# TensorE attention pipeline: the probability-times-value products and one of the paired Q-projection products take a new place in the step schedule

A Trainium2 kernel in raw Bass, reviewed for correctness before it was run.

## The reference

~~~python
import numpy as np
import jax
import jax.numpy as jnp
def _softmax(x, axis=-1):
    return jax.nn.softmax(x, axis=axis)
def _gelu(x):
    return jax.nn.gelu(x, approximate=True)
def _silu(x):
    return jax.nn.silu(x)
def _sigmoid(x):
    return jax.nn.sigmoid(x)
def _layernorm(x, axis=-1, eps=1e-05):
    m = jnp.mean(x, axis=axis, keepdims=True)
    v = jnp.var(x, axis=axis, keepdims=True)
    return (x - m) / jnp.sqrt(v + eps)
def _scatter_add(tgt, idx, src, axis=0):
    return tgt.at[idx].add(src)
def _segment_sum(src, seg, n):
    return jax.ops.segment_sum(src, seg, n)
kernel_name = 'mk_decoder_preln_d1_seqx_r8_d7a0a1'
def setup_inputs(seed: int=0):
    np.random.seed(seed)
    _w = jnp.asarray
    def _rec_inputs():
        import jax
        import jax.numpy as jnp
        _rk = jax.random.key(seed)
        x = 7.22e-05 + 1 * jax.random.normal(jax.random.fold_in(_rk, 1), (8, 128, 512), jnp.float32)
        _lenS = 128 - jax.random.randint(jax.random.fold_in(_rk, 7), (8,), 0, max(1, 128 // 4) + 1, jnp.int32)
        _lenS2 = 128 - jax.random.randint(jax.random.fold_in(_rk, 8), (8,), 0, max(1, 128 // 4) + 1, jnp.int32)
        _ctx_4096P = jax.random.normal(jax.random.fold_in(_rk, 11), (8, 16, 512), jnp.float32)
        _ctx_4096c = jax.random.dirichlet(jax.random.fold_in(_rk, 511), 0.3 * jnp.ones((16,), jnp.float32), (8, 128))
        _ctx_4096t = jnp.einsum('bsk,bkd->bsd', _ctx_4096c, _ctx_4096P)
        _ctx_4096t = _ctx_4096t * jax.lax.rsqrt(jnp.mean(jnp.square(_ctx_4096t)) + 1e-12) * 0.953939
        ctx_4096 = 4.13588e-05 + 0.999923 * (_ctx_4096t + 0.3 * jax.random.normal(jax.random.fold_in(_rk, 611), (8, 128, 512), jnp.float32))
        _validS = jnp.arange(128)[None, :] < _lenS[:, None]
        _validS2 = jnp.arange(128)[None, :] < _lenS2[:, None]
        _causal = jnp.tril(jnp.ones((128, 128), dtype=bool))
        mask_BxSxS2_bk0 = jnp.logical_not(jnp.broadcast_to(_validS2[:, None, :], (8, 128, 128)))
        return (x, ctx_4096, mask_BxSxS2_bk0)
    x, ctx_4096, mask_BxSxS2_bk0 = _rec_inputs()
    def _L0_attn_setup():
        import jax, jax.numpy as jnp
        import numpy as np
        import math
        D_MODEL = 256
        D_STATE = 16
        EXPAND = 2
        D_INNER = D_MODEL * EXPAND
        DT_RANK = math.ceil(D_MODEL / 16)
        BATCH, SEQ_LEN = (2, 64)
        key = jax.random.key(seed)
        ks = jax.random.split(key, 6)
        x = jax.random.normal(ks[0], (BATCH, SEQ_LEN, D_INNER), dtype=jnp.float32)
        A_log = jnp.log(jax.random.uniform(ks[1], (D_INNER, D_STATE), minval=0.5, maxval=16.0, dtype=jnp.float32))
        D = jnp.ones((D_INNER,), dtype=jnp.float32)
        x_proj_w = 0.02 * jax.random.normal(ks[2], (DT_RANK + 2 * D_STATE, D_INNER), dtype=jnp.float32)
        dt_init_std = DT_RANK ** (-0.5)
        dt_proj_w = jax.random.uniform(ks[3], (D_INNER, DT_RANK), minval=-dt_init_std, maxval=dt_init_std, dtype=jnp.float32)
        dt = jnp.exp(jax.random.uniform(ks[4], (D_INNER,), dtype=jnp.float32) * (math.log(0.1) - math.log(0.001)) + math.log(0.001))
        dt = jnp.clip(dt, 0.0001, None)
        dt_proj_b = dt + jnp.log(-jnp.expm1(-dt))
        return {'x': x, 'A_log': A_log, 'D': D, 'x_proj_w': x_proj_w, 'dt_proj_w': dt_proj_w, 'dt_proj_b': dt_proj_b}
    _L0_attn_all = _L0_attn_setup()
    _L0_attn_in = {k: v for k, v in _L0_attn_all.items() if k in ('A_log', 'D', 'x_proj_w', 'dt_proj_w', 'dt_proj_b')}
    del _L0_attn_all
    def _L0_xattn_setup():
        import jax, jax.numpy as jnp
        import numpy as np
        B, LQ, LK, D, H, DH = (2, 128, 128, 512, 32, 128)
        EPS = 1e-05
        def _rmsnorm(x, weight):
            var = jnp.mean(jnp.square(x), axis=-1, keepdims=True)
            return x * jax.lax.rsqrt(var + EPS) * weight
        key = jax.random.key(seed)
        ks = jax.random.split(key, 8)
        scale = 0.02
        return {'hidden_states': jax.random.normal(ks[0], (B, LQ, D), jnp.float32), 'key_value_states': jax.random.normal(ks[1], (B, LK, D), jnp.float32), 'attention_mask': jax.random.randint(ks[2], (B, LQ, LK), 0, 2) > 0, 'position_bias': jax.random.normal(ks[3], (H, LQ, LK), jnp.float32), 'ln_weight': jnp.ones((D,), jnp.float32), 'w_q': jax.random.normal(ks[4], (H * DH, D), jnp.float32) * scale, 'w_k': jax.random.normal(ks[5], (H * DH, D), jnp.float32) * scale, 'w_v': jax.random.normal(ks[6], (H * DH, D), jnp.float32) * scale, 'w_out': jax.random.normal(ks[7], (D, H * DH), jnp.float32) * scale}
    _L0_xattn_all = _L0_xattn_setup()
    _L0_xattn_in = {k: v for k, v in _L0_xattn_all.items() if k in ('position_bias', 'ln_weight', 'w_q', 'w_k', 'w_v', 'w_out')}
    del _L0_xattn_all
    def _L0_ffn_setup():
        import jax, jax.numpy as jnp
        import numpy as np
        B_SZ, S, D_IN, D_OUT = (4, 512, 512, 512)
        E, R = (16, 16)
        key = jax.random.key(seed)
        ks = jax.random.split(key, 6)
        x = jax.random.normal(ks[0], (B_SZ, S, D_IN), dtype=jnp.float32)
        W = jax.random.normal(ks[1], (D_OUT, D_IN), dtype=jnp.float32) * (1.0 / np.sqrt(D_IN))
        b = jax.random.normal(ks[2], (D_OUT,), dtype=jnp.float32) * 0.01
        A = jax.random.normal(ks[3], (E, R, D_IN), dtype=jnp.float32) * (1.0 / np.sqrt(D_IN))
        Bw = jax.random.normal(ks[4], (E, D_OUT, R), dtype=jnp.float32) * (1.0 / np.sqrt(R))
        probs = jax.random.uniform(ks[5], (E,), dtype=jnp.float32)
        probs = probs / jnp.sum(probs)
        return {'x': x, 'W': W, 'b': b, 'A': A, 'B': Bw, 'probs': probs}
    _L0_ffn_all = _L0_ffn_setup()
    _L0_ffn_in = {k: v for k, v in _L0_ffn_all.items() if k in ('W', 'b', 'A', 'B', 'probs')}
    del _L0_ffn_all
    return {'x': x, 'ctx_4096': ctx_4096, 'mask_BxSxS2_bk0': mask_BxSxS2_bk0, 'L0_attn_A_log': _L0_attn_in['A_log'], 'L0_attn_D': _L0_attn_in['D'], 'L0_attn_x_proj_w': _L0_attn_in['x_proj_w'], 'L0_attn_dt_proj_w': _L0_attn_in['dt_proj_w'], 'L0_attn_dt_proj_b': _L0_attn_in['dt_proj_b'], 'L0_xattn_position_bias': _L0_xattn_in['position_bias'], 'L0_xattn_ln_weight': _L0_xattn_in['ln_weight'], 'L0_xattn_w_q': _L0_xattn_in['w_q'], 'L0_xattn_w_k': _L0_xattn_in['w_k'], 'L0_xattn_w_v': _L0_xattn_in['w_v'], 'L0_xattn_w_out': _L0_xattn_in['w_out'], 'L0_ffn_W': _L0_ffn_in['W'], 'L0_ffn_b': _L0_ffn_in['b'], 'L0_ffn_A': _L0_ffn_in['A'], 'L0_ffn_B': _L0_ffn_in['B'], 'L0_ffn_probs': _L0_ffn_in['probs']}
def reference(x, ctx_4096, mask_BxSxS2_bk0, L0_attn_A_log, L0_attn_D, L0_attn_x_proj_w, L0_attn_dt_proj_w, L0_attn_dt_proj_b, L0_xattn_position_bias, L0_xattn_ln_weight, L0_xattn_w_q, L0_xattn_w_k, L0_xattn_w_v, L0_xattn_w_out, L0_ffn_W, L0_ffn_b, L0_ffn_A, L0_ffn_B, L0_ffn_probs):
    import jax
    import jax.numpy as jnp
    def _L0_attn_ref(x, A_log, D, x_proj_w, dt_proj_w, dt_proj_b):
        import jax, jax.numpy as jnp
        import numpy as np
        import math
        D_MODEL = 256
        D_STATE = 16
        EXPAND = 2
        D_INNER = D_MODEL * EXPAND
        DT_RANK = math.ceil(D_MODEL / 16)
        BATCH, SEQ_LEN = (2, 64)
        A = -jnp.exp(A_log)
        xp = jnp.einsum('bld,rd->blr', x, x_proj_w)
        dt_in = xp[..., :DT_RANK]
        B = xp[..., DT_RANK:DT_RANK + D_STATE]
        C = xp[..., DT_RANK + D_STATE:]
        dt = jax.nn.softplus(jnp.einsum('blr,dr->bld', dt_in, dt_proj_w) + dt_proj_b)
        dA = jnp.exp(dt[..., None] * A)
        dBx = dt[..., None] * B[:, :, None, :] * x[..., None]
        def step(h, inp):
            dA_t, dBx_t, C_t = inp
            h = dA_t * h + dBx_t
            y = jnp.einsum('bdn,bn->bd', h, C_t)
            return (h, y)
        h0 = jnp.zeros((x.shape[0], D_INNER, D_STATE), dtype=x.dtype)
        _, ys = jax.lax.scan(step, h0, (jnp.moveaxis(dA, 1, 0), jnp.moveaxis(dBx, 1, 0), jnp.moveaxis(C, 1, 0)))
        y = jnp.moveaxis(ys, 0, 1) + D * x
        return y
    def _L0_xattn_ref(hidden_states, key_value_states, attention_mask, position_bias, ln_weight, w_q, w_k, w_v, w_out):
        import jax, jax.numpy as jnp
        import numpy as np
        B, LQ, LK, D, H, DH = (2, 128, 128, 512, 32, 128)
        EPS = 1e-05
        def _rmsnorm(x, weight):
            var = jnp.mean(jnp.square(x), axis=-1, keepdims=True)
            return x * jax.lax.rsqrt(var + EPS) * weight
        x = _rmsnorm(hidden_states, ln_weight)
        b, lq, _ = x.shape
        lk = key_value_states.shape[1]
        h_q = (x @ w_q.T).reshape(b, lq, H, DH)
        h_k = (key_value_states @ w_k.T).reshape(b, lk, H, DH)
        h_v = (key_value_states @ w_v.T).reshape(b, lk, H, DH)
        score = jnp.einsum('bqhd,bkhd->bhqk', h_q, h_k)
        score = score + position_bias[None]
        m = attention_mask[:, None]
        score = jnp.where(m, score, -jnp.inf)
        score = jax.nn.softmax(score, axis=-1)
        score = jnp.where(m, score, 0.0)
        attn = jnp.einsum('bhqk,bkhd->bqhd', score, h_v).reshape(b, lq, H * DH)
        out = attn @ w_out.T
        return hidden_states + out
    def _L0_ffn_ref(x, W, b, A, B, probs):
        import jax, jax.numpy as jnp
        import numpy as np
        B_SZ, S, D_IN, D_OUT = (4, 512, 512, 512)
        E, R = (16, 16)
        out = jnp.einsum('bsd,od->bso', x, W) + b
        h = jnp.einsum('bsd,erd->bser', x, A)
        contrib = jnp.einsum('bser,e,eor->bso', h, probs, B)
        return out + contrib
    x = x + _L0_attn_ref(_layernorm(x, axis=-1), L0_attn_A_log, L0_attn_D, L0_attn_x_proj_w, L0_attn_dt_proj_w, L0_attn_dt_proj_b)
    x = x + _L0_xattn_ref(_layernorm(x, axis=-1), ctx_4096, mask_BxSxS2_bk0, L0_xattn_position_bias, L0_xattn_ln_weight, L0_xattn_w_q, L0_xattn_w_k, L0_xattn_w_v, L0_xattn_w_out)
    x = x + _L0_ffn_ref(_layernorm(x, axis=-1), L0_ffn_W, L0_ffn_b, L0_ffn_A, L0_ffn_B, L0_ffn_probs)
    return x
_drawn_inputs = setup_inputs
def setup_inputs(seed=0):
    import zlib
    import numpy as np
    out = dict(_drawn_inputs(seed))
    spreads = {'L0_attn_D': (1.0, 0.2), 'L0_xattn_ln_weight': (1.0, 0.6)}
    factors = {'L0_attn_A_log': 5.424,
     'L0_attn_x_proj_w': 2.738,
     'L0_attn_dt_proj_w': 8.0,
     'L0_attn_dt_proj_b': 3.828,
     'L0_ffn_b': 29.916,
     'L0_ffn_probs': 3.138}
    for name, (base, spread) in spreads.items():
        noise = np.random.default_rng([zlib.crc32(name.encode()), seed]).standard_normal(out[name].shape)
        drawn = base * np.exp(spread * noise) if base else spread * noise
        out[name] = jnp.asarray(drawn.astype(out[name].dtype))
    for name, factor in factors.items():
        out[name] = (out[name] * factor).astype(out[name].dtype)
    return out
~~~

## The kernel before

This version passed the check below.

Parts that the change does not touch are left out, as marked.

~~~python
from contextlib import ExitStack
import concourse.bass as bass
from concourse import mybir
F32 = mybir.dt.float32
F32R = mybir.dt.float32r
BF16 = mybir.dt.bfloat16
U8 = mybir.dt.uint8
ALU = mybir.AluOpType
ACT = mybir.ActivationFunctionType
AX_X = mybir.AxisListType.X
P = 128
B = 8
S = 128
D = 512
C = D // P
T = B * S
H = 32
N = 16
R = 16
RX = R + 2 * N
G = 4
NG = H // G
HB = B // 2
HT = HB * S
KP = 2 * G
SUMS = KP + B
STEPS = 2 * H
TRI = 3
NSTEP = 2 * N
E = 16
ER = E * 16 // P
WARM = 40
B_AT = 2
ENTRY = 12
FIRST_PAIR = 5
PAIRS = H
HALF_T = HT // 2
W11, W12, W22, S1, S2, S3, S4 = range(7)
T1, T2, T3, T4 = range(4)
Y_AT = KP + 1
KZ = KP + 5
EARLY = 11
EPS = 1e-5
MASKED = -1e30
def slot(g, j):
# ... lines 46 to 49 left out
    if g >= 5:
        more += min(j + 1, HB) if g == 5 else HB
    if g >= 7 or g == 6 and j >= KP:
        more += min(j - KP + 1, C) if g == 6 else C
    return SUMS * g + j + more
XT = [slot(1, b) - 1 for b in range(HB)]
XP = slot(1, HB) - 1
DT = [slot(1, KP + c) - 1 for c in range(C)]
YT = [slot(5, b) - 1 for b in range(HB)]
ZT = [slot(6, KP + c) - 1 for c in range(C)]
LOOP_GROUPS = (2, 5)
HOOKS = (24, 26)
T_SUM, T_TR, T_XP, T_DT, T_EXP = 273, 45, 340, 85, 234
# ... lines 63 to 66 left out
EXP_AT = DT[-1] + 2
LOG_AT = next(s for s in range(slot(1, 0), slot(NG, 0)) if due(s) >= 11 * C - 2)
# ... lines 69 to 78 left out
def decoder_layer(nc, a):
    k_dram = nc.dram_tensor("k_scratch", (STEPS, P, HT), F32, kind="Internal").ap()
    v_dram = nc.dram_tensor("v_scratch", (STEPS, P, HT), F32, kind="Internal").ap()
    xp_dram = nc.dram_tensor("xp_scratch", (2, 2, N, HT), F32, kind="Internal").ap()
    p_dram = nc.dram_tensor("p_scratch", (2, 4, 32, 4, HT // 4), F32, kind="Internal").ap()
    v_dram_g = v_dram.rearrange("(q h) p x -> q p h x", h=G)
    with ExitStack() as whole:
        def sb(stack, name, shape, dt=F32, side="left"):
            return stack.enter_context(nc.sbuf_tensor(name, shape, dt, side=side))
        pair = range(2)
        acc = whole.enter_context(nc.psum_tensor("acc", [P, 4, 512], F32))
        misc = whole.enter_context(nc.psum_tensor("misc", [P, 4, 512], F32))
        psT, psQ, psY, psS = (acc[:, i, :] for i in range(4))
        psO = psT
        four = [psQ, psS, psY, psT]
        sumX, sumY = psQ[:, 0:HALF_T], psY[:, 0:HALF_T]
        b_ps = acc[:, 3]
        h_ps = misc[:, :, :].rearrange("p c t -> p (c t)")
# ... lines 97 to 190 left out
        def sem(name):
            return whole.enter_context(nc.semaphore(name))
# ... lines 193 to 233 left out
        wa_hi, wa_lo, wb_hi, wb_lo = sem("wa_hi"), sem("wa_lo"), sem("wb_hi"), sem("wb_lo")
        wc_hi, wc_lo = sem("wc_hi"), sem("wc_lo")
        p1_done, p2_done, p3_done, p4_done = (sem(f"p{i}_done") for i in range(1, 5))
        p5_done, p6_done, p7_done = (sem(f"p{i}_done") for i in range(5, 8))
        s1_done, u_sum, w_sum = sem("s1_done"), sem("u_sum"), sem("w_sum")
        c11_done, c12_done, c21_done, c22_done = sem("c11_done"), sem("c12_done"), sem("c21_done"), sem("c22_done")
        z_full, tz_one, tz_two, tz_raw = sem("z_full"), sem("tz_one"), sem("tz_two"), sem("tz_raw")
        tz_hi, tz_lo = sem("tz_hi"), sem("tz_lo")
# ... lines 242 to 263 left out
        def known(g):
            return isinstance(g, int)
        def runs(g):
            return not known(g) or 0 <= g < STEPS
        def plain(g):
            return known(g) and g < 2 * FIRST_PAIR
        def paired(i):
            return not known(i) or FIRST_PAIR <= i < PAIRS
        def count(i):
            return i - FIRST_PAIR + 1
        def wp_count(i, pp):
            return 16 * (i - FIRST_PAIR - (pp - FIRST_PAIR) % 2) + 32
        def in_count(g, p, n):
            return n * (g // 2 + 1) if known(g) else n // 2 * (g - p) + n
# ... lines 278 to 280 left out
        def _(sp):
# ... lines 282 to 348 left out
            def step(g, par, half, i):
                p, pp = par % 2, par // 2 % 2
                if plain(g + 2):
                    sp.wait_ge(wq_lo_done, g + 1)
                    load_wq(head(g + 2, half), p)
                if p and paired(i + 2):
                    if known(g) and i + 2 == FIRST_PAIR:
                        sp.wait_ge(sum_evac, slot(NG, 0))
                    if not known(g) or i >= FIRST_PAIR:
                        sp.wait_ge(wb_lo, count(i))
                    for k in range(2):
                        sp.dma_start(wp[pp][:, k], a["wq"][head(g + 3 + k, half)]).then_inc(wp_in[pp], 16)
                if runs(g) and runs(g + 1):
                    if not known(g) or g >= 1:
                        sp.wait_ge(sb_done, g)
                    load_kb(g + 1, head(g + 1, half), 1 - p)
                if runs(g - 1):
                    sp.wait_ge(turned, g)
                    sp.dma_start(p_dram[1 - p].rearrange("q j k x -> (q j) k x"),
                                 blocks[1 - p][:, :, :, :].rearrange("p k b i -> p k (b i)")).then_inc(blocks_out[1 - p], 16)
                if runs(g):
                    if not known(g) or g >= 2:
                        sp.wait_ge(pv_done, g - 1)
                    sp.dma_start(v_sb[p][:, :, :].rearrange("p b d -> p (b d)"), v_dram[g]).then_inc(v_in[p], 16)
                    if not known(g) or g >= 2:
                        sp.wait_ge(wo_lo_done, g - 1)
                    sp.dma_start(wo_raw[p][:], a["wo"][head(g, half)]).then_inc(wo_in[p], 16)
                if runs(g - 1):
                    sp.wait_ge(blocks_out[1 - p], in_count(g - 1, 1 - p, 16))
                    if not known(g) or g >= 3:
                        sp.wait_ge(pv_done, g - 2)
                    for k in range(4):
# ... lines 381 to 406 left out
        def _(pe):
# ... lines 408 to 454 left out
            def dt_proj(half, c, out):
                return pe.matmul(out, dtw[:, c * P:(c + 1) * P], xp_sb[0:R, half], start=True, stop=True)
            k_sum(0, 4)
            for b in range(HB):
# ... lines 459 to 462 left out
            x_proj(0, misc[:, 0]).then_inc(xp_ps, 1)
            k_sum(0, 6)
            pe.wait_ge(xp_evac, 1)
            for c in range(C):
                dt_proj(0, c, misc[:, c]).then_inc(dt_ps, 1)
            k_sum(0, 7)
            def k_group(g, js=range(KP)):
                pe.wait_ge(w_lo_done, 2 * g)
                for j in js:
                    k_sum(g, j)
            def v_group(g, bs=range(B)):
                pe.wait_ge(w_lo_done, 2 * g + 1)
                for b in bs:
                    v_sum(g, b)
            v_group(0)
            pe.wait_ge(w_lo_done, 2)
            for b in range(HB):
                pe.wait_ge(sum_evac, bank_free(XT[b]))
                x_transpose(HB + b, acc[:, bank_of(XT[b])]).then_inc(sum_done, 1)
                k_sum(1, b)
            pe.wait_ge(sum_evac, max(bank_free(XP), XT[-1] + 1))
            x_proj(1, acc[:, bank_of(XP)]).then_inc(sum_done, 1)
            k_group(1, range(HB, KP))
            pe.wait_ge(w_lo_done, 3)
            for c in range(C):
                pe.wait_ge(sum_evac, max(bank_free(DT[c]), XP + 1))
                dt_proj(1, c, acc[:, bank_of(DT[c])]).then_inc(sum_done, 1)
                v_sum(1, c)
            v_group(1, range(C, B))
            for g in range(*LOOP_GROUPS):
                k_group(g)
                v_group(g)
            def y_transpose(b, out):
                for c in range(C):
                    mm = pe.transpose(out[:, c * P:(c + 1) * P], y[:, b, c], ident[:])
                return mm
            def z_transpose(half, c, out):
                for b in range(HB):
                    if c == 0:
                        pe.wait_ge(zn_done, half * HB + b + 1)
                    mm = pe.transpose(out[:, b * S:(b + 1) * S], y_tok[:, half * HB + b, c * P:(c + 1) * P], ident[:])
                return mm
            pe.wait_ge(y_ready, N)
            pe.wait_ge(w_lo_done, 2 * 5)
            for b in range(HB):
                pe.wait_ge(sum_evac, bank_free(YT[b]))
                y_transpose(b, acc[:, bank_of(YT[b])]).then_inc(sum_done, 1)
                k_sum(5, b)
            k_group(5, range(HB, KP))
            v_group(5)
            k_group(6)
            pe.wait_ge(w_lo_done, 2 * 6 + 1)
            for c in range(C):
                pe.wait_ge(sum_evac, bank_free(ZT[c]))
                z_transpose(0, c, acc[:, bank_of(ZT[c])]).then_inc(sum_done, 1)
                v_sum(6, c)
            v_group(6, range(C, B))
            k_group(NG - 1)
            v_group(NG - 1, range(1))
            for b in range(HB):
                pe.wait_ge(y_ready, NSTEP + b)
                y_transpose(HB + b, misc[:, b]).then_inc(yt_ps, 1)
            v_group(NG - 1, range(1, KZ - KP))
            pe.wait_ge(yt_evac, HB)
            for c in range(C):
                z_transpose(1, c, misc[:, c]).then_inc(zt_ps, 1)
            pe.wait_ge(z_lo_done, 1)
            def z_of(half, kc, tok):
                part = slice(tok * HALF_T, (tok + 1) * HALF_T)
                ks = range(kc * C // 2, (kc + 1) * C // 2)
                return [z_hi[:, half, c, part] for c in ks], [z_lo[:, half, c, part] for c in ks]
            def t_of(half, t):
                return [tz[half][:, t, 0, c] for c in range(C // 2)], [tz[half][:, t, 1, c] for c in range(C // 2)]
            def product(out, t, pp, m_hi, m_lo, first):
                for c in range(C // 2):
                    hi, lo = wt_hi[pp][:, t, c], wt_lo[pp][:, t, c]
                    pe.matmul(out, hi, m_hi[c], start=first and c == 0, stop=False, skip_group_check=not first)
                    pe.matmul(out, hi, m_lo[c], start=False, stop=False, skip_group_check=not first)
                    mm = pe.matmul(out, lo, m_hi[c], start=False, stop=c == C // 2 - 1, skip_group_check=not first)
                return mm
            def weff_sum_of(c):
                if c == 0:
                    pe.wait_ge(eb_done, ER)
                    pe.wait_ge(c12_done, count(PAIRS - 1))
                else:
                    pe.wait_ge(weff_sum, c)
                for e in range(ER):
                    mm = pe.matmul(psQ, ea_sb[:, e, c * P:(c + 1) * P], eb_sb[:, e], start=(e == 0), stop=(e == ER - 1))
                mm.then_inc(weff_ps, 1)
            def f_input(half, *free):
                for c in range(C):
                    pe.wait_ge(*free[c])
                    out = misc[:, c] if half else four[c]
                    for b in range(HB):
                        if c == 0:
                            pe.wait_ge(ln3_done, half * HB + b + 1)
                        mm = pe.transpose(out[:, b * S:(b + 1) * S], xn[:, half * HB + b, c * P:(c + 1) * P], ident[:])
                    mm.then_inc(zf_ps, 1)
            def step(g, par, half, i):
                p, pp = par % 2, par // 2 % 2
                if known(g) and STEPS <= g <= STEPS + 1:
                    weff_sum_of(2 * (g - STEPS))
                if known(g) and g == STEPS + 2:
                    f_input(0, (weff_sum, C), (sb_done, STEPS), (c21_done, count(PAIRS - 1)), (ot_lo_done, STEPS))
                if plain(g):
                    pe.wait_ge(wq_lo_done, g + 1)
                    if g:
                        pe.wait_ge(q_evac, g)
                    else:
                        pe.wait_ge(sum_evac, slot(NG - 1, KZ))
                    for c in range(C):
                        mm = three(psQ, wq_hi[p][:, c], wq_lo[p][:, c], z_hi[:, half, c], z_lo[:, half, c],
                                   c == 0, c == C - 1)
                    mm.then_inc(q_done, 1)
                elif paired(i) and not p:
                    pe.wait_ge(wc_lo, count(i))
                    if not known(i) or i > FIRST_PAIR:
                        pe.wait_ge(c21_done, count(i) - 1)
                    product(sumY, S2, pp, *t_of(half, T2), True).then_inc(p6_done, 1)
                    pe.wait_ge(s1_done, count(i))
                    product(sumX, W12, pp, *z_of(half, 1, 0), False).then_inc(p2_done, 1)
                elif paired(i):
                    pe.wait_ge(u_sum, count(i))
                    product(sumY, S3, pp, *t_of(half, T3), False).then_inc(p7_done, 1)
                if runs(g - 1):
                    if plain(g - 1):
                        pe.wait_ge(q_evac, g)
                    elif p:
                        pe.wait_ge(c11_done, count(i))
                        pe.wait_ge(c12_done, count(i))
                    else:
                        pe.wait_ge(c21_done, count(i) - 1)
                    pe.wait_ge(kb_in[1 - p], in_count(g - 1, 1 - p, 32))
                    if not known(g) or g > 1:
                        pe.wait_ge(sb_done, g - 1)
                    else:
                        pe.wait_ge(dbx_done, NSTEP)
                    for b in range(HB):
                        mm = pe.matmul(psS[:, b * S:(b + 1) * S], q_sb[1 - p][:, b * S:(b + 1) * S],
                                       k_sb[1 - p][:, b * S:(b + 1) * S], start=True, stop=True)
                    mm.then_inc(s_done, 1)
                if paired(i) and not p:
                    pe.wait_ge(c11_done, count(i))
                    product(sumX, S1, pp, *t_of(half, T1), True).then_inc(p5_done, 1)
                if p and paired(i + 1):
                    of = (g + 1) // H if known(g) else half
                    if known(g) and i + 1 == FIRST_PAIR:
                        pe.wait_ge(q_evac, 2 * FIRST_PAIR)
                    else:
                        pe.wait_ge(c12_done, count(i))
                    if known(g) and g == H - 1:
                        pe.wait_ge(z_lo_done, 1 + C)
                        pe.wait_ge(tz_lo, 8)
                    pe.wait_ge(wa_lo, count(i) + 1)
                    product(sumX, W11, 1 - pp, *z_of(of, 0, 0), True).then_inc(p1_done, 1)
                if known(g) and STEPS <= g <= STEPS + 1:
                    weff_sum_of(2 * (g - STEPS) + 1)
                if runs(g - 3):
                    h = (g - 3) % H if known(g) else 1
                    q = 1 - p
                    if known(g) and g == 3:
                        pe.wait_ge(z_evac, C)
                    pe.wait_ge(ot_lo_done, g - 2)
                    pe.wait_ge(wo_lo_done, g - 2)
                    for b in range(HB):
                        tok = slice(b * S, (b + 1) * S)
                        if known(g) and g - 3 == H:
                            pe.wait_ge(*((o_copied, b + 1) if b < 2 else (x2_done, b - 1)))
                        mm = three(misc[:, b], ot_hi[q][:, tok], ot_lo[q][:, tok], wo_hi[q][:], wo_lo[q][:],
                                   h == 0, h == H - 1)
                    mm.then_inc(o_done, 1)
                if paired(i) and not p:
                    pe.wait_ge(w_sum, count(i))
                    product(sumX, S4, pp, *z_of(half, 1, 1), False).then_inc(p3_done, 1)
                elif paired(i):
                    pe.wait_ge(wb_lo, count(i))
                    pe.wait_ge(c22_done, count(i))
                    product(sumY, W22, pp, *t_of(half, T4), False).then_inc(p4_done, 1)
                if known(g) and g == 2:
                    v_sum(NG - 1, B - 1)
                if runs(g - 2):
                    pv(g - 2, p)
            def pv(h, p):
                pe.wait_ge(pt_in[p], in_count(h, p, 64))
                pe.wait_ge(v_in[p], in_count(h, p, 16))
                if known(h) and h == 0:
                    pe.wait_ge(sum_evac, slot(NG, 0) - 1)
                else:
                    pe.wait_ge(ot_lo_done, h)
                for b in range(HB):
                    mm = pe.matmul(psO[:, b * S:(b + 1) * S].rearrange("p (q i) -> p q i", q=4), v_sb[p][:, b],
                                   pt_sb[p][:, :, b], start=True, stop=True)
                mm.then_inc(pv_done, 1)
            def behind(g):
                if g == 0:
                    v_sum(NG - 1, KZ - KP)
                if g == 1:
                    v_sum(NG - 1, B - 2)
                if g == 2 * FIRST_PAIR - 1:
                    pe.wait_ge(tz_lo, 4)
            pipeline(pe, step, behind)
            for half in range(2):
                for b in range(half * HB, (half + 1) * HB):
                    if half:
                        pe.wait_ge(out_ready, b - HB + 1)
                    if b == HB - 1:
                        f_input(1, *((x2_done, 2 + c + 1) for c in range(C)))
                    tok = slice(b * S, (b + 1) * S)
                    for c in range(C):
                        if b == half * HB:
                            if not half:
                                pe.wait_ge(weff_lo_done, c + 1)
                            pe.wait_ge(zf_lo_done, C * half + c + 1)
                        mm = three(four[b % HB], zf_hi[:, c, tok], zf_lo[:, c, tok], weff_hi[:, c], weff_lo[:, c],
                                   c == 0, c == C - 1)
                    mm.then_inc(f_done, 1)
        @block.scalar
        def _(act):
            def of_half(half):
                return slice(half * HB, (half + 1) * HB)
            def split_w(m, hi):
                act.wait_ge(wraw_in, 16 * C * m)
                act.activation(hi[:], wraw[:], ACT.Copy).then_inc(w_hi_done, 1)
            def bank(s):
                act.wait_ge(sum_done, s + 1)
                return acc[:, bank_of(s)]
            def k_copy(g, j):
                if g or j >= 2:
                    act.wait_ge(k_stored[j % 2], 16 * (KP // 2 * g + j // 2))
                act.activation(kst[j % 2][:], bank(slot(g, j)), ACT.Copy).then_inc(sum_evac, 1)
            def v_copy(g, b):
                q = b // 2
                if g or q >= 2:
                    act.wait_ge(v_stored[q % 2], 16 * (2 * g + q // 2))
                act.activation(vst[q % 2][:, :, b % 2], bank(slot(g, KP + b)).rearrange("p (h d) -> p h d", d=P),
                               ACT.Copy).then_inc(sum_evac, 1)
            def xt_copy(b):
                act.wait_ge(xt_ps, b + 1)
                act.activation(y_tok[:, b], misc[:, b], ACT.Copy).then_inc(xt_evac, 1)
            def xp_store(half):
                act.dma_start(xp_dram[half].rearrange("a n t -> (a n) t"), xp_sb[R:RX, half]).then_inc(xp_stored, 16)
            def dA_exp(k, c):
                half, n = k // N, k % N
                if n == 0 and c == 0:
                    act.wait_ge(sp_done, half + 1)
                act.wait_ge(da_free, k + 1)
                act.activation(dA[k % 2][:, c, :, 1:S], dt_[:, half, c, :, 1:S],
                               ACT.Exp, scale=negA[:, c, n:n + 1]).then_inc(da_ready, 1)
            def load_bc(k):
                if k >= TRI:
                    act.wait_ge(prod_done, k - TRI + 1)
                    act.wait_ge(b_ready, k - TRI + 1)
                act.wait_ge(xp_stored, 16 * (k // N + 1))
                act.dma_start(bc[k % TRI][:], xp_dram[k // N, :, k % N].partition_broadcast(P)).then_inc(bc_in[k % TRI], 16)
            def b_copy(k):
                act.wait_ge(bc_in[k % TRI], 16 * (k // TRI + 1))
                if k:
                    act.wait_ge(dbx_done, k)
                act.activation(b_ps, bc[k % TRI][:, 0], ACT.Copy).then_inc(b_ready, 1)
            def softplus_1(kind, part):
                e = u[:, 1, 2 * part:2 * part + 2]
                if kind == "exp":
                    act.wait_ge(sum_evac, DT[-1] + 1)
                    act.activation(e, e, ACT.Exp, scale=-1.0).then_inc(sp_exp, 1)
                else:
                    act.wait_ge(sp_rest, 3)
                    act.activation(e, e, ACT.Ln, bias=1.0).then_inc(sp_log, 1)
            def y0_copy(half, cs):
                act.wait_ge(u_done, half + 1)
                for c in cs:
                    act.activation(y[:, of_half(half), c], y[:, of_half(half), c], ACT.Copy,
                                   scale=dskip[:, c:c + 1]).then_inc(y0_done, 1)
            def exps(done, upto):
                for e in range(done, upto):
                    k, c = e // C, e % C
                    dA_exp(k, c)
                    if c == 1 and TRI - 1 <= k < NSTEP - 1:
                        load_bc(k + 1)
                    if c == B_AT and k:
                        b_copy(k)
                    if c == C - 1:
                        if k == 15:
                            y0_copy(1, range(C))
                return max(done, upto)
            act.wait_ge(ident_done, 1)
            act.activation(anykey[:, 0:1], ident[:, 0:1], ACT.Exp)
            for c in range(C):
                act.wait_ge(ctx_in[c], 32)
                act.activation(wk_hi[:, c], wraw[:, c], ACT.Copy).then_inc(wk_hi_0, 1)
                act.activation(ctx_hi[:, c], ctx_raw[:, c], ACT.Copy).then_inc(ctx_hi_done, 1)
            act.dma_start(y_tok[:, HB:B], a["x"][HB:B].rearrange("b t d -> t b d")).then_inc(x_in[1], 16)
            act.dma_start(maskraw[:], a["mask"].rearrange("b q k -> q b k")).then_inc(params_in, 16)
            for j in range(2):
                k_copy(0, j)
            for b in range(HB):
                xt_copy(b)
            for j in range(2, 5):
# ... lines 760 to 821 left out
            def split_wq(g, p):
                act.wait_ge(wq_in[p], in_count(g, p, 16))
                if not known(g) or g > 1:
                    act.wait_ge(q_done, g - 1)
                act.activation(wq_hi[p][:], wq_raw[p][:], ACT.Copy).then_inc(wq_hi_done, 1)
# ... lines 827 to 868 left out
            def split_wo(g, p):
                act.wait_ge(wo_in[p], in_count(g, p, 16))
                if not known(g) or g > 1:
                    act.wait_ge(o_done, g - 1)
                act.activation(wo_hi[p][:], wo_raw[p][:], ACT.Copy).then_inc(wo_hi_done, 1)
            def step(g, par, half, i):
                p, pp = par % 2, par // 2 % 2
                if plain(g + 1):
                    split_wq(g + 1, 1 - p)
                if plain(g):
                    act.wait_ge(q_done, g + 1)
                    if g > 1:
                        act.wait_ge(s_done, g - 1)
                    act.activation(q_sb[p][:], psQ, ACT.Copy).then_inc(q_evac, 1)
                elif paired(i) and not p:
                    act.wait_ge(p2_done, count(i))
                    act.wait_ge(s_done, g - 1)
                    act.activation(q_sb[0][:, 0:HALF_T], sumX, ACT.Copy).then_inc(c11_done, 1)
                if paired(i + 1) and not p:
                    act.wait_ge(wp_in[1 - pp], wp_count(i + 1, 1 - pp))
                    if not known(i) or i - 1 >= FIRST_PAIR:
                        act.wait_ge(p4_done, count(i) - 1)
                    act.activation(wt_hi[1 - pp][:, W11:W12 + 1], wp[1 - pp][:, 0], ACT.Copy).then_inc(wa_hi, 1)
                    act.activation(wt_hi[1 - pp][:, W22], wp[1 - pp][:, 1, C // 2:C], ACT.Copy).then_inc(wb_hi, 1)
                elif paired(i + 1):
                    act.wait_ge(ws_done, count(i) + 1)
                    act.activation(wt_hi[1 - pp][:, S1:S4 + 1], ws[:], ACT.Copy).then_inc(wc_hi, 1)
                if runs(g - 2):
                    split_wo(g - 2, p)
                if known(g) and g == STEPS + 1:
                    high_weff(range(2, 3))
                if p and paired(i + 1):
                    act.wait_ge(p1_done, count(i) + 1)
                    act.activation(q_s1[1 - pp][:], sumX, ACT.Copy).then_inc(s1_done, 1)
                if runs(g - 1):
                    q = 1 - p
                    act.wait_ge(mx_done, g)
# ... lines 906 to 908 left out
                    last.then_inc(exp_done, 1)
                if runs(g - 2):
                    act.wait_ge(pv_done, g - 1)
                    if not known(g) or g > 3:
                        act.wait_ge(o_done, g - 3)
                    act.activation(ot_hi[p][:], psO, ACT.Copy).then_inc(ot_hi_done, 1)
# ... lines 915 to 954 left out
        def _(dve):
# ... lines 956 to 1065 left out
            def step(g, par, half, i):
                p, pp = par % 2, par // 2 % 2
                q = 1 - p
                if known(g) and STEPS <= g <= STEPS + 1:
                    sum_weff(2 * (g - STEPS))
                if paired(i) and not p and not plain(g):
                    dve.wait_ge(p6_done, count(i))
                    dve.wait_ge(s1_done, count(i))
                    dve.tensor_tensor(q_u[:], sumY, q_s1[pp][:], ALU.add).then_inc(u_sum, 1)
                elif paired(i) and not plain(g):
                    dve.wait_ge(p7_done, count(i))
                    dve.wait_ge(w_sum, count(i))
                    dve.wait_ge(s_done, g - 1)
                    dve.tensor_tensor(q_sb[1][:, HALF_T:HT], sumY, q_w[:], ALU.add).then_inc(c22_done, 1)
                if runs(g - 1):
                    dve.wait_ge(s_done, g)
                    dve.wait_ge(bm_done, g)
                    if not known(g) or g > 2:
                        dve.wait_ge(turned, g - 2)
                    dve.tensor_tensor(prob[q][:], psS.rearrange("p (b k) -> p b k", k=S), bm[q][:], ALU.add).then_inc(sb_done, 1)
                    dve.wait_ge(sb_done, g)
                    dve.tensor_reduce(negm[q][:], prob[q][:], AX_X, ALU.max, negate=True).then_inc(mx_done, 1)
                if paired(i) and not p:
                    dve.wait_ge(p5_done, count(i))
                    dve.tensor_tensor(q_w[:], sumX, q_s1[pp][:], ALU.add).then_inc(w_sum, 1)
                if known(g):
# ... lines 1092 to 1099 left out
                    if g == STEPS + 1:
                        low_weff(range(2))
                if runs(g - 1):
                    dve.wait_ge(exp_done, g)
                    dve.reciprocal(rec[q][:], psum[q][:]).then_inc(rec_done, 1)
                    dve.wait_ge(rec_done, g)
                    dve.tensor_tensor(prob[q][:], prob[q][:], rec[q][:, :].unsqueeze(2).to_broadcast([P, HB, S]),
                                      ALU.mult).then_inc(p_ready, 1)
                    if not paired(i) or not p:
                        turn(g - 1, q)
                if paired(i) and not p:
                    dve.wait_ge(p3_done, count(i))
                    dve.wait_ge(u_sum, count(i))
                    dve.wait_ge(s_done, g - 1)
                    dve.tensor_tensor(q_sb[0][:, HALF_T:HT], sumX, q_u[:], ALU.add).then_inc(c12_done, 1)
                elif paired(i):
                    dve.wait_ge(p4_done, count(i))
                    dve.tensor_tensor(q_sb[1][:, 0:HALF_T], sumY, q_s1[pp][:], ALU.add).then_inc(c21_done, 1)
                    if runs(g - 1):
                        turn(g - 1, q)
                if runs(g - 2):
                    dve.wait_ge(ot_hi_done, g - 1)
                    dve.tensor_tensor(ot_lo[p][:], psO, ot_hi[p][:].bitcast(F32), ALU.subtract).then_inc(ot_lo_done, 1)
            def turn(h, q):
                dve.wait_ge(p_ready, h + 1)
                if not known(h) or h >= 2:
                    dve.wait_ge(blocks_out[q], in_count(h - 2, q, 16))
                dve.transpose(blocks[q][:, :, :, :].rearrange("p k b i -> p b k i"),
# ... lines 1128 to 1162 left out
            def behind(g):
# ... lines 1164 to 1174 left out
                if 6 <= g < 9:
                    low_t(0, {6: [T2], 7: [T1], 8: [T3, T4]}[g])
                if g in (10, 11):
                    low_t(1, range(g - 10, g - 9))
# ... lines 1179 to 1197 left out
        def _(pool):
# ... lines 1199 to 1253 left out
            def add_y(k):
# ... lines 1255 to 1273 left out
                if k == HOOKS[0]:
                    inverse_root(3, 0, True)
                if k == 28:
                    low_z()
# ... lines 1278 to 1292 left out
            low_wq(0, 0)
            inverse_root(4, 1, True)
            def step(g, par, half, i):
                p, pp = par % 2, par // 2 % 2
                if plain(g + 1):
                    low_wq(g + 1, 1 - p)
                if paired(i + 1) and not p:
                    raw0, raw1 = wp[1 - pp][:, 0], wp[1 - pp][:, 1]
                    a_part, b_part = slice(0, C // 2), slice(C // 2, C)
                    pool.wait_ge(wp_in[1 - pp], wp_count(i + 1, 1 - pp))
                    if not known(i) or i >= FIRST_PAIR:
                        pool.wait_ge(wb_lo, count(i))
                    pool.tensor_tensor(ws[:, 0], raw1[:, a_part], raw1[:, b_part], ALU.add).then_inc(ws_one, 1)
# ... lines 1306 to 1311 left out
                    pool.tensor_tensor(wt_lo[1 - pp][:, W11:W12 + 1].rearrange("p t c d -> p (t c) d"), raw0,
                                       wt_hi[1 - pp][:, W11:W12 + 1].bitcast(F32).rearrange("p t c d -> p (t c) d"),
                                       ALU.subtract).then_inc(wa_lo, 1)
                elif paired(i + 1):
                    pool.wait_ge(wc_hi, count(i) + 1)
                    pool.tensor_tensor(wt_lo[1 - pp][:, S1:S4 + 1], ws[:], wt_hi[1 - pp][:, S1:S4 + 1].bitcast(F32),
                                       ALU.subtract).then_inc(wc_lo, 1)
                    pool.wait_ge(wb_hi, count(i) + 1)
                    pool.tensor_tensor(wt_lo[1 - pp][:, W22], wp[1 - pp][:, 1, C // 2:C],
                                       wt_hi[1 - pp][:, W22].bitcast(F32), ALU.subtract).then_inc(wb_lo, 1)
                if runs(g):
                    sh = g // H if known(g) else half
                    if known(g) and g == 0:
                        pool.wait_ge(mask_done, 1)
                        pool.wait_ge(da_free, NSTEP + 2)
                    pool.wait_ge(kb_in[p], in_count(g, p, 32))
                    if not known(g) or g >= 2:
                        pool.wait_ge(sb_done, g - 1)
                    pool.tensor_tensor(bm[p][:], bias[p][:, :].unsqueeze(1).to_broadcast([P, HB, S]),
                                       maskadd[:, sh * HB:(sh + 1) * HB], ALU.add).then_inc(bm_done, 1)
                if runs(g - 2):
                    pool.wait_ge(wo_hi_done, g - 1)
                    pool.tensor_tensor(wo_lo[p][:], wo_raw[p][:], wo_hi[p][:].bitcast(F32), ALU.subtract).then_inc(wo_lo_done, 1)
            def t_sums(half, z, parts=(0, 1)):
# ... lines 1336 to 1342 left out
                if 1 in parts:
                    pool.wait_ge(tz_one, 2 - half)
                    pool.tensor_tensor(t[T2], b22, t[T1], ALU.subtract).then_inc(tz_two, 1)
                    pool.wait_ge(tz_two, 2 - half)
                    pool.tensor_tensor(t[T4], b21, t[T2], ALU.subtract).then_inc(tz_raw, 1)
            def behind(g):
                if g == 0:
# ... lines 1350 to 1377 left out
def kernel(**inputs):
# ... lines 1379 to 1411 left out
    for name, v in arrays.items():
        v = np.ascontiguousarray(v)
        given[f"in_{name}"] = v
        a[name] = nc.dram_tensor(f"in_{name}", v.shape, mybir.dt.from_np(v.dtype), kind="ExternalInput").ap()
    a["out"] = nc.dram_tensor("out_x", x.shape, F32, kind="ExternalOutput").ap()
# ... lines 1417 to 1420 left out
~~~

## The change

The change gives the transposed probabilities more time to come back through DRAM before TensorE needs them. The `pv` of a head moves from the end of step h+2 to the early part of step h+3, behind the first projection product of that step. In even paired steps the `S2` product is issued after `pv`, so that `W12`, whose inputs are ready earliest, runs first and ScalarE can copy `c11` sooner. Semaphores and counts stay as they were; only TensorE's issue order changes.

~~~diff
--- before.py
+++ after.py
@@ -574,17 +574,20 @@
                         mm = three(psQ, wq_hi[p][:, c], wq_lo[p][:, c], z_hi[:, half, c], z_lo[:, half, c],
                                    c == 0, c == C - 1)
                     mm.then_inc(q_done, 1)
                 elif paired(i) and not p:
-                    pe.wait_ge(wc_lo, count(i))
-                    if not known(i) or i > FIRST_PAIR:
-                        pe.wait_ge(c21_done, count(i) - 1)
-                    product(sumY, S2, pp, *t_of(half, T2), True).then_inc(p6_done, 1)
                     pe.wait_ge(s1_done, count(i))
                     product(sumX, W12, pp, *z_of(half, 1, 0), False).then_inc(p2_done, 1)
                 elif paired(i):
                     pe.wait_ge(u_sum, count(i))
                     product(sumY, S3, pp, *t_of(half, T3), False).then_inc(p7_done, 1)
+                if runs(g - 3):
+                    pv(g - 3, 1 - p)
+                if paired(i) and not p and not plain(g):
+                    pe.wait_ge(wc_lo, count(i))
+                    if not known(i) or i > FIRST_PAIR:
+                        pe.wait_ge(c21_done, count(i) - 1)
+                    product(sumY, S2, pp, *t_of(half, T2), True).then_inc(p6_done, 1)
                 if runs(g - 1):
                     if plain(g - 1):
                         pe.wait_ge(q_evac, g)
                     elif p:
@@ -639,10 +642,8 @@
                     pe.wait_ge(c22_done, count(i))
                     product(sumY, W22, pp, *t_of(half, T4), False).then_inc(p4_done, 1)
                 if known(g) and g == 2:
                     v_sum(NG - 1, B - 1)
-                if runs(g - 2):
-                    pv(g - 2, p)
             def pv(h, p):
                 pe.wait_ge(pt_in[p], in_count(h, p, 64))
                 pe.wait_ge(v_in[p], in_count(h, p, 16))
                 if known(h) and h == 0:
~~~

## The check

The check is the build for the chip, then a run in the instruction-level simulator with its race detector on. The run must end, and the outputs must be finite and agree with the reference within bounds. The ways it can end:

A. it passes
B. a data race: two accesses to the same memory (SBUF, PSUM or DRAM) that nothing orders, a PSUM bank conflict among them
C. a semaphore race: a wait that different increments can meet, or an increment or clear that is not ordered with a wait and can change what the wait sees
D. deadlock or hang: instructions wait on each other for ever, whether the build finds the cycle, the simulator stops, or the run times out
E. NaN or inf turns up in an output or on the way
F. wrong values: finite, but they differ from the reference by more than the check allows
G. a read of memory that was never written or still holds another tile's data, or an access out of bounds
H. the build refuses the kernel: no space, an operand or instruction that the hardware rules do not allow, or a check of the builder such as low-precision accumulation
I. the chip stops the program with an error

## The review, before the run

The change touches TensorE's order only, so the main risk is a wait that now stands in front of the instruction that satisfies it. Races come second.

**Index and parity of the moved call.** `pv(g - 3, 1 - p)` passes the parity of head g-3, which is opposite to that of g. `in_count(h, p, 64)` and `in_count(h, p, 16)` therefore still name the right buffer and count. Head 0 now runs at g=3, and head 63 runs at g=66, which is STEPS+2.

**Bank of `psO` (acc bank 0).** `pe.wait_ge(ot_lo_done, h)` still holds `pv(h)` until DVE has read head h-1. ScalarE's read of head h-1 precedes that DVE read. This is safe.

**`v_sb` and `pt_sb` reuse.** SP waits on `pv_done` counts, which mean the same heads as before. SP step g now waits for `pv(g-2)` in PE step g+1. The inputs PE needs up to that point come from SP step g-1 or earlier: `wq` for g+1, and `v` and `pt` for g-2. There is no cycle here.

**`sumY` and S2.** S2 still waits for `wc_lo` and `c21_done`. S3 and W22 still follow it in PE order, and `u_sum` still waits for `p6_done`. This is safe.

**`sumX` and W12.** W12 loses the preceding S2 waits but needs only `s1_done`, plus the `wa_lo` already awaited for W11. The `q_s1` buffer stays protected, because PE passes `c21_done` before it issues the next W11.

**Steady state across engines.** ACT step g ends with `act.wait_ge(pv_done, g - 1)`, now met in PE step g+1. Before that `pv`, PE step g+1 needs one of these:
- `q_evac`, from the start of ACT step g;
- `s1_done`, from ACT step g before its `ot_hi`;
- `u_sum`, from the start of DVE step g.

All of these come before the blocked instructions. The output projection in PE step g waits for `ot_lo_done, g - 2`. That is head g-3, whose `pv` now stands earlier in the same step. The loop body does not lock up.

**Half switch.** At g=H+3 the output projection waits for `o_copied` and `x2_done`, and `pv(H)` is issued before it. ACT and DVE can therefore leave step H+2.

**The tail deserves the least trust.** The `weff_sum_of` waits at g=64 and g=65 work out:
- `weff_sum_of(0)` does not depend on the delayed `pv`.
- `weff_sum` 1 and 3 come at the start of DVE steps 64 and 65, after `pv(61)` and `pv(62)`.
- The visible code puts the other sums ahead of the `ot_lo` at the end of the DVE step.

At g=66 the PE step starts with `f_input(0, (weff_sum, C), (sb_done, STEPS), (c21_done, count(PAIRS - 1)), (ot_lo_done, STEPS))`. The new `if runs(g - 3): pv(g - 3, 1 - p)` comes after it.

For c=3, `f_input` overwrites `four[3]`, which is `psT`, the same bank as `psO`. It first executes `pe.wait_ge(ot_lo_done, 64)`. DVE adds one to `ot_lo_done` per head, so 64 requires head 63:
- DVE step 65 waits `ot_hi_done, 64`.
- ACT step 65 waits `pv_done, 64`.
- The 64th `pv_done` comes from `pv(63)`, which PE now issues in step 66 after `f_input`.

PE executes in order, so it sits at `ot_lo_done >= 64` with the count at 63. ACT is stuck at `pv_done >= 64` with 63, and DVE is stuck at `ot_hi_done >= 64` with 63. Before the change `pv(63)` ran at the end of step 65, so the wait could be met. Nothing else visible increments these semaphores, and extra increments would have broken the exact counts of the earlier version.

**Numerics, shapes and reads.** Operands, accumulation flags and shapes are unchanged. No earlier race or unwritten read turned up.

Chances: A 2%, B 2%, C 1%, D 92%, E 0.5%, F 1%, G 1%, H 0.5%, I 0%.

Forecast: D

## The result

The version deadlocked.

~~~text
DeadlockException: Deadlock detected!
simulate(): machine quiescent with 30 timeline(s) still parked — deadlock:
  core 0 I-1158: parked on SemWait { wait: SyncWait { sync_type: semaphore, id: 244, ant_name: Some("out_ready"), wait_mode: sem_ge_imm, wait_value: Some(1), wait_reg: None }, receive_overhead_ns: 0 }
  core 0 I-4836: parked on DeviceAcquire { device: Engine { engine: PE, component: WAIT_STAGE }, role: OTHER, parts: DeviceParts { mask: 65535, mode: 0 } }
  core 0 I-4836: parked on SemWait { wait: SyncWait { sync_type: semaphore, id: 197, ant_name: Some("ot_lo_done"), wait_mode: sem_ge_imm, wait_value: Some(64), wait_reg: None }, receive_overhead_ns: 29 }
  core 0 I-4837: parked on DeviceAcquire { device: Engine { engine: PE, component: WAIT_STAGE }, role: OTHER, parts: DeviceParts { mask: 65535, mode: 0 } }
  core 0 I-4838: parked on DeviceAcquire { device: Engine { engine: PE, component: WAIT_STAGE }, role: OTHER, parts: DeviceParts { mask: 65535, mode: 0 } }
  core 0 I-4839: parked on DeviceAcquire { device: Engine { engine: PE, component: WAIT_STAGE }, role: OTHER, parts: DeviceParts { mask: 65535, mode: 0 } }
  core 0 I-4842: parked on DeviceAcquire { device: Engine { engine: PE, component: WAIT_STAGE }, role: OTHER, parts: DeviceParts { mask: 65535, mode: 0 } }
  core 0 I-6646: parked on SemWait { wait: SyncWait { sync_type: semaphore, id: 191, ant_name: Some("pv_done"), wait_mode: sem_ge_imm, wait_value: Some(64), wait_reg: None }, receive_overhead_ns: 4 }
  core 0 I-7877: parked on SemWait { wait: SyncWait { sync_type: semaphore, id: 196, ant_name: Some("ot_hi_done"), wait_mode: sem_ge_imm, wait_value: Some(64), wait_reg: None }, receive_overhead_ns: 7 }
  core 0 I-7879: parked on DeviceAcquire { device: Engine { engine: DVE, component: WAIT_STAGE }, role: OTHER, parts: DeviceParts { mask: 65535, mode: 0 } }
  core 0 I-7881: parked on DeviceAcquire { device: Engine { engine: DVE, component: WAIT_STAGE }, role: OTHER, parts: DeviceParts { mask: 65535, mode: 0 } }
  core 0 I-7883: parked on DeviceAcquire { device: Engine { engine: DVE, component: WAIT_STAGE }, role: OTHER, parts: DeviceParts { mask: 65535, mode: 0 } }
  core 0 I-7885: parked on DeviceAcquire { device: Engine { engine: DVE, component: WAIT_STAGE }, role: OTHER, parts: DeviceParts { mask: 65535, mode: 0 } }
  core 0 I-7887: parked on DeviceAcquire { device: Engine { engine: DVE, component: WAIT_STAGE }, role: OTHER, parts: DeviceParts { mask: 65535, mode: 0 } }
[cut]
~~~

## The repair

A later version passed the same check. Against the failing version:

~~~diff
--- before.py
+++ after.py
@@ -556,38 +556,38 @@
                     for b in range(HB):
                         if c == 0:
                             pe.wait_ge(ln3_done, half * HB + b + 1)
                         mm = pe.transpose(out[:, b * S:(b + 1) * S], xn[:, half * HB + b, c * P:(c + 1) * P], ident[:])
                     mm.then_inc(zf_ps, 1)
             def step(g, par, half, i):
                 p, pp = par % 2, par // 2 % 2
                 if known(g) and STEPS <= g <= STEPS + 1:
                     weff_sum_of(2 * (g - STEPS))
-                if known(g) and g == STEPS + 2:
-                    f_input(0, (weff_sum, C), (sb_done, STEPS), (c21_done, count(PAIRS - 1)), (ot_lo_done, STEPS))
                 if plain(g):
                     pe.wait_ge(wq_lo_done, g + 1)
                     if g:
                         pe.wait_ge(q_evac, g)
                     else:
                         pe.wait_ge(sum_evac, slot(NG - 1, KZ))
                     for c in range(C):
                         mm = three(psQ, wq_hi[p][:, c], wq_lo[p][:, c], z_hi[:, half, c], z_lo[:, half, c],
                                    c == 0, c == C - 1)
                     mm.then_inc(q_done, 1)
                 elif paired(i) and not p:
                     pe.wait_ge(s1_done, count(i))
                     product(sumX, W12, pp, *z_of(half, 1, 0), False).then_inc(p2_done, 1)
                 elif paired(i):
                     pe.wait_ge(u_sum, count(i))
                     product(sumY, S3, pp, *t_of(half, T3), False).then_inc(p7_done, 1)
                 if runs(g - 3):
                     pv(g - 3, 1 - p)
+                if known(g) and g == STEPS + 2:
+                    f_input(0, (weff_sum, C), (sb_done, STEPS), (c21_done, count(PAIRS - 1)), (ot_lo_done, STEPS))
                 if paired(i) and not p and not plain(g):
                     pe.wait_ge(wc_lo, count(i))
                     if not known(i) or i > FIRST_PAIR:
                         pe.wait_ge(c21_done, count(i) - 1)
                     product(sumY, S2, pp, *t_of(half, T2), True).then_inc(p6_done, 1)
                 if runs(g - 1):
                     if plain(g - 1):
                         pe.wait_ge(q_evac, g)
                     elif p:
~~~

## Which parts matter

Each of these was run through the same check:

- only the part of the repair at lines 565 to 566 (from `if known(g) and g == STEPS + 2:`) of the failing version: deadlocked, as before
- only the part of the repair at lines 585 to 585 (from `if paired(i) and not p and not plain(g):`) of the failing version: deadlocked, as before

## Why

The fault is an order on TensorE, made by two lines of `step` in the failing version. At the top of the step stands `f_input(0, (weff_sum, C), (sb_done, STEPS), (c21_done, count(PAIRS - 1)), (ot_lo_done, STEPS))`, for g = STEPS + 2 = 66. Further down the same step stands the new `if runs(g - 3): pv(g - 3, 1 - p)`, which at g = 66 issues `pv(63)`.

The waiter therefore comes first in code order and the instruction it depends on comes second, in one in-order stream. Before the change `pv(63)` was issued at the end of step 65, ahead of `f_input`.

The counts are these. `ot_lo_done` rises by one per head, so 64 means all heads 0 to 63. The fourth pair given to `f_input` guards `four[3]`, which is `psT`. That is the bank `psO` in which `pv` leaves its result, so waiting for 64 is the right condition.

The last increment needs three links:
- DVE, at the end of its step 65, runs `dve.wait_ge(ot_hi_done, g - 1)`, which is 64, and only then writes `ot_lo` for head 63.
- ACT, near the end of its step 65, runs `act.wait_ge(pv_done, g - 1)`, also 64, and only then writes `ot_hi`.
- The 64th `pv_done` comes from `pv(63)`, which TensorE would issue after `f_input`.

The tool shows each link: I-4836 parked on `ot_lo_done` at 64, I-6646 on `pv_done` at 64, I-7877 on `ot_hi_done` at 64. Several of the other visible entries are instructions waiting for the PE or DVE wait stage behind these.

The output projection at g = 66 also waits for `ot_lo_done` at 64 (`pe.wait_ge(ot_lo_done, g - 2)`), but it stands after `pv(63)`. Since `pv_done` never reached 64, TensorE had not got past `pv(63)`, so the parked wait is the one in `f_input`. It is the last of the four there, so the waits on `weff_sum`, `sb_done` and `c21_done` had been met.

The repair removes the two-line call at the top and puts the same two lines after `pv(g - 3, 1 - p)`. Now `pv(63)` is issued first, with its own wait `pe.wait_ge(ot_lo_done, h)` at 63. ACT and DVE finish step 65, `ot_lo_done` reaches 64, and `f_input` may take the bank. The wait value is unchanged, so this is a cure and not a silencing.

Both halves are needed, as the part runs show:
- With only the insertion, the early call still stands in front of `pv(63)`, so the same cycle remains.
- With only the deletion, `f_input(0, ...)` is never issued. The visible code then blocks later: the closing loop waits `pe.wait_ge(zf_lo_done, C * half + c + 1)` at b = 0, before the only other call, `f_input(1, ...)`, at b = HB - 1. That reading takes `zf_lo_done` to follow `zf_ps`, whose consumer is left out. The tool message for this run is not shown.

The later place of `S2` and the earlier `W12` have no part in the fault. Both remain in the version that passes, and so does the move of `pv` to step h+3, which is at fault only through its order with `f_input` at g = 66.

The shown evidence does not settle which code owns I-1158, parked on `out_ready` at 1. The visible TensorE wait on that semaphore lies after the pipeline, where TensorE never arrived. The list is also cut.

## On a chip

The chip would hang too. The cycle is made of the program's own semaphore waits, the PSUM page of the Trainium skill says matmuls start and complete in program order, and the skill's page on debugging hangs names unsatisfiable waits as a cause of kernel hangs. A chip run was not run.

## The review in hindsight

The review was right in both cause and letter. The deciding step was to take the moved `pv` past the steady state to its last trip. It found that head 63 now falls in g = 66, and read what else TensorE issues at the top of that step: "The new `if runs(g - 3): pv(g - 3, 1 - p)` comes after it." It then worked out all three waits at 64, which are the three waits at 64 in the tool's message as shown.

Its finding that the loop body does not lock up also holds, since the run got as far as the tail.

One sentence claims more than the text allows: "The visible code puts the other sums ahead of the `ot_lo` at the end of the DVE step." The sums it speaks of are not in the visible code; they probably lie in the lines left out of DVE's `step`, so their place was inferred. The inference did no harm: TensorE passed the wait on `weff_sum` at C before it parked on `ot_lo_done`.

## What to carry to other kernels

When an instruction moves to a later pipeline step, redo the drain as well as the steady state: find the step its last trip now falls in and list every wait that the same engine issues before it there. For each such wait, follow the count back through the other engines. If the last increment needs the moved instruction, the wait must stand behind it. Keep the wait's value when it guards a reused bank, and move the waiting call instead.
